# A change to a kernel

A Trainium2 kernel in raw Bass. Each change is traced through the code before it is run; then its result is given, and at the end why.

## The inputs

The reference program's inputs, by name, type and shape:

~~~text
x: float32 [1250, 512]
src: int32 [20000]
dst: int32 [20000]
L0_gnn_W: float32 [512, 512]
L0_gnn_a: float32 [1024, 1]
L0_gnn_base_w: float32 [512, 512]
L0_gnn_spline_w: float32 [512, 512, 8]
L1_gnn_W: float32 [3, 512, 512]
L1_gnn_b: float32 [3, 512]
L1_gnn_gamma: float32 [3, 512]
L1_gnn_beta: float32 [3, 512]
~~~

## The kernel

This version passes the check below. Parts that the changes do not touch are left out, as marked.

~~~python
from contextlib import ExitStack
import concourse.bass as bass
from concourse import mybir
F32 = mybir.dt.float32
F32R = mybir.dt.float32r
F16 = mybir.dt.float16
BF16 = mybir.dt.bfloat16
I32 = mybir.dt.int32
ALU = mybir.AluOpType
ACT = mybir.ActivationFunctionType
AX = mybir.AxisListType.X
P = 128
N = 1250
D = 512
E = 20000
LAYERS = 3
NT = -(-N // P)
NP = NT * P
DC = D // P
NG = 3
G = 418
NGP = NG * G
# ... lines 23 to 26 left out
KS = 5
WIN = P // FINE
STRIPS = NP // STRIP
THR = STRIPS + 2
# ... lines 31 to 42 left out
BUFS = 3
LOTS = CHUNKS // VIS
SPL = 8
KB = SPL + 1
BLK = DC * D
INV_STEP = 2.5
LEAK = 0.2
BEND = 1 - LEAK
# ... lines 51 to 54 left out
TWINS = SPL // 2
TURNS = TWINS * HALVES
# ... lines 57 to 59 left out
YB = 4
SQUARE_BLOCKS = KB
FIRST_TILES = 5
V_STATS = {1: (0, 1), 2: (2,), 5: (5, 6), 6: (7, 8)}
V_DONE = {2: (0, 3), 7: (5, 9)}
# ... lines 65 to 81 stand in the diff
DEG_AT = 256
SLOTS = 2
ERING = 3
# ... lines 85 to 90 left out
LN_TILES = ((0, 6), (6, 10))
MEAN_BANKS = (4, 5, 0)
PIECES = [(c, 0, N) for c in range(DC - 1)] + [(DC - 1, g * G, min((g + 1) * G, N)) for g in range(NG)]
VAR_BANKS = (6, 1)
SUM_BANK = (7, 4, 4)
def build(nc, x, xT, src_flat, dst_flat, WT, a_c, wk, gwT, gvec, outT):
    c16_dram = nc.dram_tensor("c16_scratch", (P, NT, NP), F16, kind="Internal").ap()
    dv_dram = nc.dram_tensor("dv_scratch", (NP,), F32, kind="Internal").ap()
    with ExitStack() as ctx:
        def sem(name):
            return ctx.enter_context(nc.semaphore(name))
        base = 16512
        used = {}
        def at(name, col, shape, dt):
            size = 1
            for s in shape:
                size *= s
            size = size * (2 if dt in (F16, BF16) else 4)
            used[name] = (col, col + -(-size // 4))
            return nc.alloc_sbuf_tensor_at(name, [P, *shape], dt, offset=base + 4 * col)
        Z1, Z2, Z3, Z4, Z5 = 0, 12800, 31232, 36352, 50432
        AT = at("AT", Z1, [SLOTS, 2, NT, HALF], F16)
        SHIFTED = at("SHIFTED", Z1 + 5120, [NP], F32)
# ... lines 114 to 133 stand in the diff
        WKh = at("WKh", Z2, [2 * KB - 2, 2, BLK // 2], F16)
        WK0 = at("WK0", Z4 + 9304, [2, 2, BLK // 2], F16)
        GWH = at("GWH", Z2, [DC, D], F32R)
        XH = at("XH", Z2 + 2048, [DC, NP], F32R)
        XL = at("XL", Z2 + 7168, [DC, NP], F32R)
        GSQ = at("GSQ", Z2 + 16384, [BLK], F16)
        GSQ1 = at("GSQ1", Z2 + 12288, [BLK], F16)
        GWf = at("GWf", Z4 + 11520, [DC, D], F32)
        GWL = at("GWL", Z2 + 16384, [DC, D], F32R)
        hx = at("hx", Z3, [NT, D], F32)
# ... lines 144 to 146 left out
        AGG = at("AGG", Z3, [DC, NGP], F32)
        Z = at("Z", Z3, [DC, NGP], F32)
        hH = at("hH", Z4, [NT, D], F16)
        hL = at("hL", Z4 + 11520, [NT, D], F16)
        OR = at("OR", Z4 + 5120, [BUFS, VIS, P], F16)
        OM = at("OM", Z4 + 8192, [BUFS, VIS, MOV], F16)
# ... lines 153 to 172 left out
        def small(name, shape, dt=F32):
            h = at(name, z5[0], shape, dt)
            z5[0] = -(-used[name][1] // 8) * 8
            return h
        ident = small("ident", [P])
        ones = small("ones", [P])
        ident16 = small("ident16", [P], F16)
        ones16 = small("ones16", [P], F16)
        iota = small("iota", [WIDE], F16)
        chunk = small("chunk", [KS])
        koff = small("koff", [STEPS])
        later = small("later", [P], F16)
        ctl = small("ctl", [1], I32)
        flag = small("flag", [4])
        acol = small("acol", [2 * DC])
        cen = small("cen", [SPL])
# ... lines 189 to 198 stand in the diff
        gpar = small("gpar", [3, LAYERS, DC])
        bnz = small("bnz", [NG, 6])
        bnm = small("bnm", [2])
        bnc = small("bnc", [4, DC])
        wsi = small("wsi", [2], I32)
        den = small("den", [NT])
        rden = small("rden", [NT])
        bex = small("bex", [NT])
# ... lines 207 to 227 left out
        LOW = at("LOW", dvb_at, [NP], F32)
# ... lines 229 to 236 left out
        bank = ctx.enter_context(nc.psum_tensor("bank", [P, 8, 512], F32))
        bank16 = bank[:, :, :].rearrange("p b c -> p (b c)").bitcast(F16).rearrange("p (b c) -> p b c", b=8)
        pads_set = sem("pads_set")
        consts_set = sem("consts_set")
# ... lines 241 to 263 left out
        rises_set = sem("rises_set")
        rises_done = sem("rises_done")
        ctl_set = sem("ctl_set")
# ... lines 267 to 276 left out
        wa_done = sem("wa_done")
        wa_set = sem("wa_set")
        wa_squared = sem("wa_squared")
        mask_set = sem("mask_set")
# ... lines 281 to 291 stand in the diff
        hi_in = [sem(f"hi_in{q}") for q in range(2 * SLOTS)]
        lo_in = [sem(f"lo_in{q}") for q in range(2 * SLOTS)]
        rows_copied = sem("rows_copied")
        bent = sem("bent")
# ... lines 296 to 312 left out
        h_rows = sem("h_rows")
        h_high = sem("h_high")
        h_low = sem("h_low")
        masked = sem("masked")
        counts_final = sem("counts_final")
        exps = sem("exps")
        att_high = sem("att_high")
        att_low = sem("att_low")
# ... lines 321 to 377 left out
        def down(col):
            return bass.AP(col.tensor, col.offset, [col.ap[0], [0, P]])
        def fours(onehot):
            return onehot.rearrange("p k (a b) -> p k a b", b=FAN)
        def ex(s):
            return EX[:, s % ERING, :]
        def mask_of(s):
            return MSK[:, s % ERING, 0:NP]
        def place(s):
            return s % (2 * SLOTS), 16 * (s // (2 * SLOTS) + 1)
        def turned(s, part):
            return AT[:, s // 2 % SLOTS, part, :, s % 2 * P:(s % 2 + 1) * P]
        def width_of(i):
            t0, t1 = GROUP_TILES[i]
            return min(t1 * P, NGP) - t0 * P
        def columns_of(i, part, j):
            t0 = GROUP_TILES[i][0]
# ... lines 395 to 400 left out
        trow = flat_bank[:, 0:NP]
# ... lines 402 to 421 left out
        def _(sp):
# ... lines 423 to 426 left out
            sp.dma_start(acol[:, :], a_c).then_inc(a_in, 16)
            sp.wait_ge(pads_set, 1)
            sp.dma_start(hx[:, 0:FIRST_TILES, :], x[0:FIRST_TILES * P, :].rearrange("(t p) d -> p t d", p=P)
                         ).then_inc(x_first, 16)
            sp.dma_start(Wt[:, :, :], WT.rearrange("(c p) d -> p c d", p=P)).then_inc(att_in, 16)
            sp.dma_start(hx[:, FIRST_TILES:NT - 1, :], x[FIRST_TILES * P:(NT - 1) * P, :].rearrange("(t p) d -> p t d", p=P)
                         ).then_inc(x_in, 16)
            sp.dma_start(hx[0:TAIL, NT - 1, :], x[(NT - 1) * P:N, :]).then_inc(x_in, 16)
            for i in range(KB):
                if i >= 2:
                    sp.wait_ge(wk_in(i - 2), wk_count(i - 2))
# ... lines 438 to 443 stand in the diff
                    sp.wait_ge(agg_unit, pair_done(s // 2 - SLOTS))
                sp.wait_ge(att_high, s + 1)
                sp.dma_start(turned(s, 0), HL[:, s % 2, 0, :], transpose=True).then_inc(hi_in[q], 16)
                sp.wait_ge(att_low, s + 1)
                sp.dma_start(turned(s, 1), HL[:, s % 2, 1, :], transpose=True).then_inc(lo_in[q], 16)
                for t in range(2 * s, min(2 * s + 2, NT)):
                    sp.dma_start(c16_dram[:, t, :], C16[:, t, :]).then_inc(c16_out, 16)
            sp.wait_ge(agg_unit, DC * len(GROUP_TILES))
            sp.dma_start(XT[:, :, 0:N], xT.rearrange("(c p) n -> p c n", p=P)).then_inc(xT_in, 16)
            for l in range(LAYERS):
                if l > 0:
                    sp.wait_ge(gw_low, l)
                    sp.wait_ge(gw_squares, l)
                sp.dma_start(GWf[:, :, :], gwT[l].rearrange("(c p) o -> p c o", p=P)).then_inc(gw_in, 16)
                if l == 0:
                    sp.wait_ge(dvc_set, 1)
                    with nc.allow_non_contiguous_dma(reason="a column of each tile of nodes"):
                        sp.dma_start(bass.AP(dv_dram.tensor, 0, [[1, P], [P, NT]]), dvc[:, :]).then_inc(dv_out, 16)
                    sp.wait_ge(dv_out, 16)
                    sp.dma_start(dvb[:, :], bass.AP(dv_dram.tensor, 0, [[0, P], [1, NP]])).then_inc(dvb_set, 16)
                    sp.wait_ge(k_used, NG * UNITS + RING)
                    sp.wait_ge(c16_out, 16 * NT)
                    sp.dma_start(C16[:, :, :], c16_dram).then_inc(c16_in, 16)
            for i, (c, n0, n1) in enumerate(PIECES):
                sp.wait_ge(out_set, i + 1)
                sp.dma_start(outT[c * P:(c + 1) * P, n0:n1], Z[:, c, n0:n1]).then_inc(stored, 16)
            sp.wait_ge(stored, 16 * len(PIECES))
        @block.gpsimd
        def _(pool):
            nc.gpsimd.memset(hx[:, NT - 1, :], 0.0).then_inc(pads_set, 1)
# ... lines 474 to 481 left out
            nc.gpsimd.iota(koff[:, :], pattern=[[WIDE, STEPS]], base=0, channel_multiplier=0,
                           allow_small_or_imprecise_dtypes=True).then_inc(consts_set, 1)
            nc.gpsimd.memset(ident[:, :], 0.0)
            pool.drain()
            nc.gpsimd.affine_select(out=ident[:, :], in_=ident[:, :], compare_op=ALU.not_equal, fill=1.0, base=0,
# ... lines 487 to 495 stand in the diff
            def split_weights(l):
                pool.wait_ge(gw_high, l + 1)
                nc.gpsimd.tensor_tensor(GWL[:, :, :], GWf[:, :, :], GWH[:, :, :].bitcast(F32), ALU.subtract
# ... lines 499 to 503 left out
            nc.gpsimd.memset(XH[:, :, N:NP].bitcast(F32), 0.0).then_inc(xpads_zero, 1)
            pool.wait_ge(k_used, (NG - 1) * UNITS + RING + XL_FREE)
            nc.gpsimd.memset(XL[:, :, N:NP].bitcast(F32), 0.0).then_inc(xpads_zero, 1)
            pool.wait_ge(c16_in, 16)
            for t in range(NT):
                d = C16[:, t, t * P:(t + 1) * P]
                nc.gpsimd.tensor_tensor(d, d, ident16[:, :], ALU.add).then_inc(cf_set, 1)
# ... lines 511 to 514 left out
        def _(act):
# ... lines 516 to 519 left out
            nc.scalar.copy(s16[:, :, :], sT[:, :, :]).then_inc(s16_set, 1)
            def rows_fanned(i):
                k0, k1 = SLOT_SETS[i]
                act.wait_ge(split_done, i + 1)
                nc.scalar.copy(rwin[:, k0:k1, :], wide(rI[:, k0:k1], FAN)).then_inc(rwin_set, 1)
            def copy_group(n):
# ... lines 526 to 528 left out
                dst = C16[:, :, n * VIS * STRIP:(n + 1) * VIS * STRIP].rearrange("p j (b w) -> p j b w", b=2)
                nc.scalar.copy(dst, src).then_inc(sub_copied, 1)
            def statistics(t):
                if t < FIRST_TILES:
# ... lines 533 to 543 stand in the diff
                act.wait_ge(x_stats, i + 1)
                nc.scalar.activation(lnr[:, 0, t0:t1], mvx[:, t0:t1, 1:2].rearrange("p t k -> p (t k)"), ACT.Sqrt,
                                     bias=tiny[:, 1:2])
                nc.scalar.activation(lnr[:, 0, t1:t2], mv[:, 2, t1:t2], ACT.Sqrt, bias=tiny[:, 1:2], scale=1.0 / D
                                     ).then_inc(ln_rowstd, 1)
            def activations(t):
# ... lines 550 to 588 stand in the diff
            rows_fanned(1)
            for n in range(GROUPS):
# ... lines 591 to 598 left out
                    roots(0, *V_DONE[2], FIRST_TILES)
                if n == ROOTS_B:
# ... lines 601 to 623 stand in the diff
                    q, full = place(s - 2)
                    act.wait_ge(hi_in[q], full)
                nc.scalar.mul(HL[:, s % 2, 0, :], ex(s), rden[:, s:s + 1]).then_inc(att_high, 1)
            def aggregated(i, k0, k1):
                t0 = GROUP_TILES[i][0] * P
                for k in range(k0, k1):
                    act.wait_ge(agg_unit, DC * i + k + 1)
                    nc.scalar.mul(AGG[:, k, t0:t0 + width_of(i)], sums_of(i, k), 1.0 / WEIGHT_SCALE).then_inc(agg_out, 1)
            def weights_high(u):
                act.wait_ge(wscale_set, 1)
# ... lines 634 to 644 stand in the diff
                    aggregated(OUT_AFTER[s - 1], 2, DC)
                if s in OUT_AFTER:
# ... lines 647 to 649 left out
            nc.scalar.activation(mv[:, 1, 0:1], tiny[:, 0:1], ACT.Silu)
# ... lines 651 to 654 left out
            def middle(n):
# ... lines 656 to 658 left out
                nc.scalar.activation(as_half(kr[:, n % 3, :]), agg_half(g, h), ACT.Abs, bias=cen[:, j:j + 1],
                                     scale=INV_STEP).then_inc(k_far, 1)
            def nearest(n):
                act.wait_ge(k_far, n + 1)
                nc.scalar.activation(kr[:, n % 3, :], kr[:, n % 3, :], ACT.Abs, bias=cen[:, 4:5]).then_inc(k_near, 1)
# ... lines 664 to 765 left out
            def deviations(i):
                t = slice(*LN_TILES[i])
                act.wait_ge(ln_var, i + 1)
                nc.scalar.activation(rsd[:, t], bank[:, VAR_BANKS[i], 0:t.stop - t.start], ACT.Sqrt, bias=tiny[:, 1:2],
                                     scale=1.0 / D).then_inc(ln_std, 1)
# ... lines 771 to 798 left out
            for l in range(LAYERS):
# ... lines 800 to 803 left out
                if not last:
                    act.wait_ge(gw_in, 16 * (l + 2))
                    act.wait_ge(y_done, (l + 1) * NT)
                    nc.scalar.copy(GWH[:, :, :], GWf[:, :, :]).then_inc(gw_high, 1)
                    gw_squared(l + 1, GSQ1)
                for c in range(DC):
                    act.wait_ge(bn_var, l * DC + (c + 1))
                    nc.scalar.activation(bnc[:, 2, c:c + 1], bnm[:, 1:2], ACT.Sqrt, bias=tiny[:, 1:2]).then_inc(bn_std, 1)
                    act.wait_ge(bn_set, l * DC + (c + 1))
                    for k, n0, n1 in (PIECES if last else [(c, 0, NGP)]):
                        if k == c:
                            nc.scalar.activation(Z[:, c, n0:n1], Z[:, c, n0:n1], ACT.Relu, bias=bnc[:, 1, c:c + 1],
                                                 scale=bnc[:, 0, c:c + 1]).then_inc(relu_set, 1)
                    if not last:
                        act.wait_ge(relu_set, l * DC + (c + 1))
                        nc.scalar.copy(XH[:, c, 0:N], Z[:, c, 0:N]).then_inc(x_high, 1)
        @block.vector
        def _(dve):
            V = nc.vector
            V.memset(ones[:, :], 1.0)
            V.memset(ones16[:, :], 1.0)
            V.memset(later[:, :], 1.0)
# ... lines 826 to 832 stand in the diff
            dve.drain()
            V.memset(wsc[:, :], 0.0).then_inc(consts2_set, 1)
            for i, (free, n) in enumerate(((g_onehots_used, 2), (g_copied, 1), (k_used, RING),
# ... lines 836 to 842 left out
            dve.wait_ge(consts_set, 1)
            for k in range(KS):
                V.tensor_scalar(BF[:, k, :], thr[:, :], dF[:, k:k + 1], None, ALU.is_gt).then_inc(firsts_in, 1)
            V.tensor_copy(d16[:, :, :], dT[:, :, :]).then_inc(d16_set, 1)
# ... lines 847 to 877 left out
            def row_moments(t0, t1):
                dve.drain()
                for t in range(t0, t1):
                    ins = V.bn_aggr(mvx[:, t, :], bnx[:, t, :])
                ins.then_inc(x_stats, 1)
            def row_scales(i, t0, t1, t2):
# ... lines 884 to 888 left out
                V.tensor_tensor(lnr[:, 1, t1:t2], mv[:, 1, t1:t2], lnr[:, 0, t1:t2], ALU.mult).then_inc(ln_rows, 1)
            def block_squares():
                dve.wait_ge(sq_done, 1)
                V.tensor_tensor_reduce(out=JSD[:, :], in0=ident[:, :], in1=bank[:, 3, 0:P], scale=1.0, scalar=0.0,
                                       op0=ALU.mult, op1=ALU.add, accum_out=wss[:, 0:1]).then_inc(sq_read, 1)
            def order_check():
                V.tensor_tensor(drise[:, :, :], dT[:, :, 1:FINE + 1], dT[:, :, 0:FINE], ALU.subtract)
                V.tensor_tensor(rises[0:1, :], first16[0:1, 1:STRIPS + 1], first16[0:1, 0:STRIPS], ALU.subtract)
                dve.drain()
                V.tensor_scalar(flat2(jrise[:, :, :]), flat2(drise[:, :, :]), 0.0, None, ALU.is_lt, ALU.add,
                                accum_out=flag[:, 0:1])
                V.tensor_scalar(rises[0:1, :], rises[0:1, :], float(WIN - 1), None, ALU.is_gt, ALU.add,
                                accum_out=flag[0:1, 1:2]).then_inc(rises_set, 1)
            def order_flag():
                dve.wait_ge(rises_done, 1)
# ... lines 904 to 915 stand in the diff
                    dve.wait_ge(sub_counted, n - BUFS + 1)
                if n in (0, 4):
# ... lines 918 to 933 left out
                if n == SCALES_A:
                    row_scales(0, *V_DONE[2], FIRST_TILES)
# ... lines 936 to 947 stand in the diff
                V.tensor_scalar(rI[:, 0:CHUNKS], sI[:, 0:CHUNKS], P - 1, None, ALU.bitwise_and)
                V.tensor_scalar(jI[:, 0:CHUNKS], sI[:, 0:CHUNKS], 7, None, ALU.arith_shift_right)
                dve.drain()
                V.tensor_copy(rall[:, :, :], wide(rI[:, 0:CHUNKS], FAN))
                V.scalar_tensor_tensor(kall[:, :], bank[:, 6, 0:CHUNKS], float(NT), jI[:, 0:CHUNKS], ALU.mult, ALU.add)
                dve.drain()
                with dve.Fori(0, STEPS) as n:
                    dve.drain()
                    V.tensor_scalar(kcur[:, :, :], wide(kall[:, :], FAN), koff[:, bass.ds(n, 1)], None, ALU.subtract
# ... lines 957 to 966 left out
                    V.tensor_copy(C16[:, :, bass.ds(n * SUB, SUB)], bank[:, 4, 0:WIDE].rearrange("p (d j) -> p j d", j=NT)
                                  ).then_inc(g_copied, 1)
                dve.wait_ge(g_copied, 1 + STEPS)
            V.memset(junk[:, 0:1], 0.0).then_inc(counts_final, 1)
# ... lines 971 to 977 stand in the diff
                                       op0=ALU.mult, op1=ALU.max, accum_out=mx[:, 0, s:s + 1]).then_inc(masked, 1)
# ... lines 979 to 991 stand in the diff
                                       ).then_inc(att_set, 1)
                dve.wait_ge(att_set, s + 1)
                V.tensor_scalar(den[:, s:s + 1], den[:, s:s + 1], 1e-30, 1.0 / WEIGHT_SCALE, ALU.max, ALU.mult)
                dve.drain()
                V.reciprocal(rden[:, s:s + 1], den[:, s:s + 1]).then_inc(inv_set, 1)
            def attention_low(s):
# ... lines 998 to 1000 left out
                    dve.wait_ge(lo_in[q], full)
                V.scalar_tensor_tensor(HL[:, s % 2, 1, :], ex(s), rden[:, s:s + 1], HL[:, s % 2, 0, :], ALU.mult, ALU.subtract
# ... lines 1003 to 1010 stand in the diff
                dve.drain()
                V.tensor_scalar(wsi[:, 0:1], wsc[:, 1:2].bitcast(I32), 23, None, ALU.arith_shift_right)
                dve.drain()
                V.tensor_scalar(wsi[:, 1:2], wsi[:, 0:1], 125, None, ALU.subtract)
# ... lines 1015 to 1017 left out
                V.tensor_scalar(wsi[:, 1:2], wsi[:, 0:1], -1, 141, ALU.mult, ALU.add)
# ... lines 1019 to 1022 left out
            def weights_low(m):
                dve.wait_ge(wk_high, m + 1)
                V.scalar_tensor_tensor(weights(m)[:, 1, :], raw_weights(m), wsc[:, 0:1], weights(m)[:, 0, :],
                                       ALU.mult, ALU.subtract).then_inc(wk_low, 1)
# ... lines 1027 to 1031 left out
            def cube_inner(n):
                V.tensor_tensor(kb[:, n % 2, :], kr[:, n % 3, :], kb[:, n % 2, :], ALU.mult).then_inc(k_cube, 1)
# ... lines 1034 to 1042 left out
            def silu_low(g, h):
# ... lines 1044 to 1046 left out
                V.tensor_tensor(flat(slot[:, 1, :, :]), ks(i)[:, :], flat(slot[:, 0, :, :]), ALU.subtract).then_inc(k_low, 1)
            def turn_low(n):
                i = turn_item(n)
                dve.wait_ge(k_high, i + 1)
                V.tensor_tensor(kh[n % 2][:, 1, :], ks(i)[:, :], kh[n % 2][:, 0, :], ALU.subtract).then_inc(k_low, 1)
            def both(u):
                return BHL[:, u % RING, :, :, :].rearrange("p i c n -> p i (c n)")
            def upper(n):
# ... lines 1055 to 1058 left out
                mask = bass.AP(km[:, :].tensor, km[:, :].offset, [km[:, :].ap[0], [0, 2], km[:, :].ap[1]])
                V.tensor_tensor(both(u), kh[n % 2], mask, ALU.mult).then_inc(k_upper, 1)
            def lower(n):
# ... lines 1062 to 1064 left out
                V.tensor_tensor(both(u + 1), kh[n % 2], both(u), ALU.subtract).then_inc(k_lower, 1)
            def copied(g):
                dve.wait_ge(k_used, g * UNITS + (UNITS + RING))
                dve.wait_ge(xT_in, 16)
                dve.wait_ge(xpad_set, 1)
                for c in range(DC):
# ... lines 1071 to 1079 stand in the diff
            attention(1)
            attention_low(0)
            attention_low(1)
# ... lines 1083 to 1125 left out
            def input_bounds():
# ... lines 1127 to 1134 left out
                for l in range(1, LAYERS):
                    ins = V.scalar_tensor_tensor(gsx[:, l, 1:2], gxw[:, l - 1, 0:1], float(NGP), gxw[:, l - 1, 1:2],
# ... lines 1137 to 1294 left out
        def _(pe):
            mm = nc.tensor.matmul
            pe.wait_ge(consts2_set, 1)
            pe.wait_ge(firsts_in, 1)
            for k in range(KS):
                pe.wait_ge(firsts_in, k + 1)
                ins = mm(bank[:, 3, 0:THR], (later if k == 0 else ones16)[:, :], BF[:, k, :], start=(k == 0),
                         stop=(k == KS - 1))
            ins.then_inc(firsts_done, 1)
            for i, (k0, k1) in enumerate(SLOT_SETS):
                for k in range(KS):
# ... lines 1306 to 1308 left out
                    ins = mm(bank[:, (1, 3)[i], k0:k1], s16[:, k, :], Sel[:, k, k0:k1], start=(k == 0), stop=(k == KS - 1))
# ... lines 1310 to 1312 left out
                for k in range(KS):
                    ins = mm(bank[:, (0, 2)[i], k0:k1], d16[:, k, :], Sel[:, k, k0:k1], start=False, stop=(k == KS - 1))
                ins.then_inc(keys_done, 1)
            def count(n):
                for v in range(VIS):
                    out = bank[:, 4 + 2 * (n % 2) + v // PER_BANK, v % PER_BANK * MOV:(v % PER_BANK + 1) * MOV]
                    ins = mm(out, OR[:, n % BUFS, v, :], OM[:, n % BUFS, v, :], start=True, stop=True)
                ins.then_inc(sub_counted, 1)
            def vectors(d):
# ... lines 1322 to 1325 left out
                for c in range(DC):
                    ins = mm(bank[:, 2, WA_AT + 2 * d:WA_AT + 2 * d + 2], Wt[:, c, d * P:(d + 1) * P], ab[:, :, c],
                             start=(c == 0), stop=(c == DC - 1))
                if d == DC - 1:
                    ins.then_inc(wa_done, 1)
            def block_squares(i):
                pe.wait_ge(wk_in(i), wk_count(i))
                top = WKf[:, i, :].bitcast(BF16).rearrange("p (n k) -> p n k", k=2)[:, :, 1]
                for q in range(BLK // P):
                    part = top[:, q * P:(q + 1) * P]
                    ins = mm(bank[:, 3, 0:P], part, part, start=(i == 0 and q == 0),
                             stop=(i == SQUARE_BLOCKS - 1 and q == BLK // P - 1))
                if i == SQUARE_BLOCKS - 1:
                    ins.then_inc(sq_done, 1)
# ... lines 1340 to 1370 stand in the diff
                    pe.wait_ge(sub_copied, n - 1)
                count(n)
                for d in VECTORS_AT.get(n, ()):
                    vectors(d)
                if n == BOUND_AT:
                    vector_norm()
# ... lines 1377 to 1393 stand in the diff
                pe.wait_ge(sub_copied, GROUPS)
                for k in range(KS):
                    for c0, part in ((k * FINE, d16), (CHUNKS + k * FINE, s16)):
                        ins = mm(bank[:, 6, c0:c0 + FINE], part[:, k, :], ident16[:, 0:P:WIN], start=True, stop=True)
                ins.then_inc(g_keys, 1)
                window = bank[:, 4, 0:WIDE]
                with pe.Fori(0, STEPS) as n:
                    pe.wait_ge(g_copied, n + 1)
                    mm(window, later[0:1, :], iota[0:1, :], start=True, stop=False)
                    with pe.Fori(0, LOTS // 2) as q:
                        for i in range(2):
                            pe.wait_ge(g_onehots, n * LOTS + q * 2 + (i + 1))
                            for v in range(VIS):
                                ins = mm(window, OR[:, i, v, :], OMW[:, i, v, :], start=False, stop=False)
                            ins.then_inc(g_onehots_used, 1)
                    mm(window, later[0:1, :], iota[0:1, :], start=False, stop=True).then_inc(g_counted, 1)
                pe.wait_ge(g_copied, 1 + STEPS)
            pe.wait_ge(sub_copied, GROUPS)
            pe.wait_ge(consts_set, 2)
            def degrees():
                for t in range(NT):
                    for s in range(NT):
                        ins = mm(bank[:, 3, DEG_AT + t:DEG_AT + t + 1], C16[:, s, t * P:(t + 1) * P], ones16[:, 0:1],
                                 start=(s == 0), stop=(s == NT - 1))
                ins.then_inc(degs_done, 1)
# ... lines 1419 to 1421 left out
            def attend(i, k):
                out = sums_of(i, k)
                t0, t1 = GROUP_TILES[i]
# ... lines 1425 to 1433 left out
                for j in range(NT):
                    ins = mm(out, hH[:, j, k * P:(k + 1) * P], columns_of(i, 1, j), start=False, stop=(j == NT - 1))
# ... lines 1436 to 1448 left out
            def variances(i):
                pe.wait_ge(ln_sqadded, i + 2)
                t0, t1 = LN_TILES[i]
                for t in range(t0, t1):
                    ins = mm(bank[:, VAR_BANKS[i], t - t0:t - t0 + 1], LNS[:, t * P:(t + 1) * P], ones[:, 0:1],
# ... lines 1454 to 1586 left out
~~~

## The check

Each version is built for the chip and then run in the instruction-level simulator with its race detector on. The run must end, and the outputs must be finite and agree with the reference within bounds. A version can fail by a data race, a semaphore race, a deadlock, NaN or inf, wrong values, a read of memory that it has not written, or a refusal by the build. The simulator fills memory that was never written with NaN and refuses most reads of bytes that still belong to an earlier tile. The race detector takes semaphore waits and drains, with what follows from them, as order. Queue order serves between TensorE's matmuls and transposes, except in the row-tile case below; on another engine it does not order a compute instruction's write after an earlier compute instruction's read, whatever the distance. It also counts as data races, when nothing orders them, two engines on one PSUM bank and 32-partition quadrant, reads included; two matmuls from different row tiles of one tiling mode into one bank and quadrant; and two Pool instructions in which different Q7 cores both read or both write the same 16 partitions, the cores being counted from each operand's start partition. A wait on an engine's compute instruction covers its earlier compute instructions. Most reads of SBUF or PSUM bytes last written under another tensor's name are refused, padding included.

## Change 1, to the kernel above

~~~diff
--- before.py
+++ after.py
@@ -65,17 +65,20 @@
 S_STATS = {0: 4, 6: 9}
 VECTORS_AT = {1: (0, 1), 2: (2, 3)}
 VECTORS_OUT, BOUND_AT = 3, 4
-BOUND = 1.02
+UNIT = 64.0
+SHIFT = 1480.0
 ORDER, ORDER_SUM, ORDER_FLAG = 3, 5, 6
 ROOTS_A, ROOTS_B = 2, 8
-SCALES_A, SCALES_B = 4, 10
-TURN_AT = (5, 6, 8, 9, 11, 12, 14, 15, 16, 17)
-COLS = 4
-ROW_AT, ST_AT, WA_AT, NORM_AT = 256, 384, 448, 460
-ROUND_AT = 2
+SCALES_A, SCALES_B = 4, 9
+H_AT = (5, 6, 7, 8, 9, 11, 12, 13, 14, 15)
+ROWS_IN = (11, 16, 18)
+COLS_IN = (12, 17, 19)
+H_SETS = ((0, 4), (4, 8), (8, 10))
+ST_AT, WA_AT, NORM_AT = 384, 448, 460
 GROUP_TILES = ((0, 2), (2, 4), (4, 6), (6, 8), (8, 10))
 OUT_AFTER = {3: 0, 5: 1, 7: 2}
-ROWS_AT = (11, 17)
+ROWS_AT = (13, 18)
+OWN_MASKS = 2
 SCALE_STEP, SQUARES_STEP = 6, 4
 WEIGHTS_AT = {7: 0, 8: 1}
 AGG_NEEDED = (2, 4, 5)
@@ -114,20 +117,21 @@
         OMW = at("OMW", Z1, [2, VIS, WIDE], F16)
         C16 = at("C16", Z1 + 6400, [NT, NP], F16)
         Wt = at("Wt", Z1, [DC, D], F32)
-        hT = at("hT", Z1 + 2048, [2, DC, P], F32)
-        wcol = at("wcol", Z1 + 3072, [DC, COLS], F32)
-        wjunk = at("wjunk", Z1 + 3104, [DC], F32)
-        wsum = at("wsum", Z1 + 3112, [1], F32)
-        bnx = at("bnx", Z1 + 3120, [NT, 6], F32)
-        mvx = at("mvx", Z1 + 3184, [NT, 2], F32)
-        d16 = at("d16", Z1 + 3328, [KS, P], F16)
-        s16 = at("s16", Z1 + 3648, [KS, P], F16)
-        JST = at("JST", Z1 + 4096, [2, D], F16)
+        hT = at("hT", Z1, [2, DC, NP], F16)
+        bnx = at("bnx", Z1 + 6144, [NT, 6], F32)
+        mvx = at("mvx", Z1 + 6208, [NT, 2], F32)
+        wraw = at("wraw", Z1 + 6232, [DC, 2], F32)
+        wjunk = at("wjunk", Z1 + 6240, [DC, 2], F32)
+        wsum = at("wsum", Z1 + 6248, [1], F32)
+        wunit = at("wunit", Z1 + 6256, [DC, 2], F32)
+        wsplit = at("wsplit", Z1 + 6264, [3, DC, 2], F16)
+        d16 = at("d16", Z4 + 10752, [KS, P], F16)
+        s16 = at("s16", Z4 + 11072, [KS, P], F16)
+        JST = at("JST", Z4 + 10496, [D], F16)
         BF = at("BF", Z1 + 4608, [KS, THR], F16)
         thr = at("thr", Z1 + 5416, [THR], F16)
         negs = at("negs", Z1 + 5584, [STRIPS], F16)
         first16 = at("first16", Z1 + 5744, [THR], F16)
-        strow = at("strow", Z4 + 10496, [2, P], F32)
         XT = at("XT", Z1, [DC, NGP], F32)
         LNS = at("LNS", Z1 + 5024, [NP], F32)
         WKf = at("WKf", Z2, [KB, BLK], F32)
@@ -189,10 +193,11 @@
         tiny = small("tiny", [2])
         mv = small("mv", [3, NT])
         lnr = small("lnr", [2, NT])
-        st = small("st", [NT, COLS])
+        st = small("st", [NT, 2])
+        sbend = small("sbend", [NT])
         mx = small("mx", [3, NT])
         wss = small("wss", [1])
-        bnd = small("bnd", [2])
+        bnd = small("bnd", [5])
         near = small("near", [NT])
         wsc = small("wsc", [4])
         dvc = small("dvc", [NT])
@@ -281,11 +286,11 @@
         wa_norm = sem("wa_norm")
         bound_in = sem("bound_in")
         bound_set = sem("bound_set")
-        h_turned = sem("h_turned")
-        h_cols = sem("h_cols")
-        strow_done = sem("strow_done")
-        strow_set = sem("strow_set")
-        st_done = sem("st_done")
+        hT_in = [sem(f"hT_in{b}") for b in range(len(H_SETS))]
+        wn_set = sem("wn_set")
+        rows_in = sem("rows_in")
+        cols_in = sem("cols_in")
+        sbend_set = sem("sbend_set")
         st_set = sem("st_set")
         sq_done = sem("sq_done")
         sq_read = sem("sq_read")
@@ -438,6 +443,13 @@
                 sp.dma_start(WKf[:, i, :].rearrange("p (c o) -> p c o", c=DC),
                              wk[i * D:(i + 1) * D, :].rearrange("(c p) o -> p c o", p=P)).then_inc(wk_in(i), 16)
             sp.dma_start(gpar[:, :, :, :], gvec).then_inc(gpar_in, 16)
+            sp.wait_ge(wa_done, 1)
+            for b, (t0, t1) in enumerate(H_SETS):
+                for t in range(t0, t1):
+                    sp.wait_ge(h_high, t + 1)
+                    sp.dma_start(hT[:, 0, :, t * P:(t + 1) * P], hH[:, t, :], transpose=True).then_inc(hT_in[b], 16)
+                    sp.wait_ge(h_low, t + 1)
+                    sp.dma_start(hT[:, 1, :, t * P:(t + 1) * P], hL[:, t, :], transpose=True).then_inc(hT_in[b], 16)
             for s in range(NT):
                 q, _ = place(s)
                 if s // 2 >= SLOTS:
@@ -487,9 +499,6 @@
                                     pattern=[[-1, P]], channel_multiplier=1)
             pool.drain()
             nc.gpsimd.tensor_copy(ident16[:, :], ident[:, :]).then_inc(consts_set, 1)
-            for t in range(NT):
-                pool.wait_ge(h_high, t + 1)
-                nc.gpsimd.tensor_tensor(hL[:, t, :], hx[:, t, :], hH[:, t, :], ALU.subtract).then_inc(h_low, 1)
             pool.wait_ge(agg_unit, DC * len(GROUP_TILES))
             nc.gpsimd.memset(XT[:, :, N:NGP], 0.0).then_inc(xpad_set, 1)
             nc.gpsimd.memset(LNS[:, NGP:NP], 0.0).then_inc(xpad_set, 1)
@@ -533,11 +542,11 @@
                     act.wait_ge(x_first, 16)
                 else:
                     act.wait_ge(x_in, 32)
-                nc.scalar.activation(JST[:, 0, :], hx[:, t, :], ACT.Identity, accum_out=mv[:, 0, t:t + 1])
+                nc.scalar.activation(JST[:, :], hx[:, t, :], ACT.Identity, accum_out=mv[:, 0, t:t + 1])
                 act.drain()
                 nc.scalar.mul(mv[:, 1, t:t + 1], mv[:, 0, t:t + 1], -1.0 / D)
                 act.drain()
-                nc.scalar.activation(JST[:, 1, :], hx[:, t, :], ACT.Square, bias=mv[:, 1, t:t + 1],
+                nc.scalar.activation(JST[:, :], hx[:, t, :], ACT.Square, bias=mv[:, 1, t:t + 1],
                                      accum_out=mv[:, 2, t:t + 1])
                 act.drain()
             def roots(i, t0, t1, t2):
@@ -550,39 +559,28 @@
                 act.wait_ge(ln_rows, 1 if t < FIRST_TILES else 2)
                 nc.scalar.activation(hx[:, t, :], hx[:, t, :], ACT.Relu, bias=lnr[:, 1, t:t + 1],
                                      scale=lnr[:, 0, t:t + 1]).then_inc(h_rows, 1)
-            def turned(t):
-                act.wait_ge(h_turned, t + 1)
-                if t >= 2:
-                    act.wait_ge(strow_done, t - 1)
-                nc.scalar.copy(hT[:, t % 2, :, :], bank[:, 3, :]).then_inc(h_cols, 1)
-            def dots(t):
-                act.wait_ge(strow_done, t + 1)
-                if t >= 2:
-                    act.wait_ge(st_done, t - 1)
-                nc.scalar.copy(strow[0:COLS, t % 2, :], bank[0:COLS, 2, ROW_AT:ROW_AT + P]).then_inc(strow_set, 1)
+            def rounded(t):
+                act.wait_ge(h_rows, t + 1)
+                nc.scalar.copy(hH[:, t, :], hx[:, t, :]).then_inc(h_high, 1)
             def columns_out():
-                act.wait_ge(st_done, NT)
-                nc.scalar.copy(st[:, :, :].rearrange("p t k -> p (t k)"), bank[:, 2, ST_AT:ST_AT + NT * COLS]
+                act.wait_ge(cols_in, len(H_SETS))
+                nc.scalar.copy(st[:, :, :].rearrange("p t k -> p (t k)"), bank[:, 2, ST_AT:ST_AT + NT * 2]
                                ).then_inc(st_set, 1)
             def vectors():
                 act.wait_ge(wa_done, 1)
                 both = bank[:, 2, WA_AT:WA_AT + 2 * DC].rearrange("p (c k) -> p c k", k=2)
-                nc.scalar.copy(wcol[:, :, 0:2], both)
-                nc.scalar.mul(wcol[:, :, 2:3], both[:, :, 0:1], BEND)
-                nc.scalar.mul(wcol[:, :, 3:4], both[:, :, 0:1], -BEND).then_inc(wa_set, 1)
-                act.wait_ge(wa_set, 1)
-                nc.scalar.activation(wjunk[:, :], wcol[:, :, 1:2].rearrange("p c k -> p (c k)"), ACT.Square,
-                                     accum_out=wsum[:, 0:1]).then_inc(wa_squared, 1)
+                nc.scalar.copy(wraw[:, :, :], both).then_inc(wa_set, 1)
+                nc.scalar.activation(wjunk[:, :, :].rearrange("p c k -> p (c k)"), bank[:, 2, WA_AT:WA_AT + 2 * DC],
+                                     ACT.Square, accum_out=wsum[:, 0:1]).then_inc(wa_squared, 1)
             def vector_bound():
                 act.wait_ge(wa_norm, 1)
                 nc.scalar.activation(bnd[:, 0:1], bank[:, 2, NORM_AT:NORM_AT + 1], ACT.Sqrt, bias=tiny[:, 0:1],
-                                     scale=BOUND * D).then_inc(bound_in, 1)
+                                     scale=1.0 / (UNIT * UNIT)).then_inc(bound_in, 1)
             def rows_low(b):
                 c0, c1 = b * 512, min((b + 1) * 512, NP)
-                act.wait_ge(st_done, c1 // P)
+                act.wait_ge(rows_in, b + 1)
                 act.wait_ge(rises_set, 1)
-                act.wait_ge(bound_in, 1)
-                nc.scalar.activation(SHIFTED[:, c0:c1], trow[:, c0:c1], ACT.Identity, bias=bnd[:, 0:1])
+                nc.scalar.activation(SHIFTED[:, c0:c1], trow[:, c0:c1], ACT.Identity, bias=cen[:, 7:8])
                 nc.scalar.mul(LOW[:, c0:c1], trow[:, c0:c1], LEAK).then_inc(rows_copied, 1)
             rows_fanned(0)
             statistics(3)
@@ -601,23 +599,18 @@
                     roots(1, *V_DONE[7], NT)
                     nc.scalar.activation(mv[:, 0, 0:1], tiny[:, 0:1], ACT.Exp)
                 for t in range(NT):
-                    if n == TURN_AT[t]:
-                        turned(t)
-                for t in range(NT):
-                    if n == TURN_AT[t] + 1:
-                        dots(t)
-                for t in range(NT):
-                    if n == TURN_AT[t] - 1:
+                    if n == H_AT[t]:
                         activations(t)
+                        rounded(t)
                 for b in range(2):
                     if n == ROWS_AT[b]:
                         rows_low(b)
+            rows_low(2)
             columns_out()
-            rows_low(2)
             def exponential(s):
                 act.wait_ge(bent, s + 1)
                 act.wait_ge(exp_bias, s + 1)
-                nc.scalar.activation(ex(s), ex(s), ACT.Exp, bias=bex[:, s:s + 1]).then_inc(exps, 1)
+                nc.scalar.activation(ex(s), ex(s), ACT.Exp, bias=bex[:, s:s + 1], scale=bnd[:, 0:1]).then_inc(exps, 1)
             def weight_high(s):
                 act.wait_ge(inv_set, s + 1)
                 if s >= 2:
@@ -634,11 +627,20 @@
                 if u >= 2:
                     act.wait_ge(wk_low, u - 1)
                 nc.scalar.mul(weights(u)[:, 0, :], raw_weights(u), wsc[:, 0:1]).then_inc(wk_high, 1)
+            def mask(s):
+                act.wait_ge(counts_final, 1)
+                act.wait_ge(mask_set, s)
+                if s >= ERING:
+                    act.wait_ge(att_low, s - ERING + 1)
+                nc.scalar.activation(mask_of(s), C16[:, s, :], ACT.Sign).then_inc(mask_set, 1)
             exponential(0)
             exponential(1)
+            mask(2)
             weight_high(0)
             for s in range(1, NT):
                 weight_high(s)
+                if s + 2 < NT:
+                    mask(s + 2)
                 if s + 1 < NT:
                     exponential(s + 1)
                 if s - 1 in OUT_AFTER:
@@ -826,7 +828,7 @@
             V.memset(flag[:, :], 0.0)
             dve.drain()
             V.memset(later[0:1, :], 0.0)
-            for k, v in enumerate([1.5 - j for j in range(TWINS)] + [-2.0, 2.0, 1.0]):
+            for k, v in enumerate([1.5 - j for j in range(TWINS)] + [-2.0, 2.0, 1.0, SHIFT]):
                 V.memset(cen[:, k:k + 1], v)
             V.memset(tiny[:, 0:1], 1e-30)
             V.memset(tiny[:, 1:2], EPS)
@@ -904,12 +906,23 @@
                 V.tensor_tensor(flag[0:1, 2:3], bank[0:1, 0, 0:1], flag[0:1, 1:2], ALU.add)
                 dve.drain()
                 V.tensor_copy(ctl[0:1, :], flag[0:1, 2:3]).then_inc(ctl_set, 1)
-            def rounded(t):
-                dve.wait_ge(h_rows, t + 1)
-                V.tensor_copy(hH[:, t, :], hx[:, t, :]).then_inc(h_high, 1)
+            def low_half(t):
+                dve.wait_ge(h_high, t + 1)
+                V.tensor_tensor(hL[:, t, :], hx[:, t, :], hH[:, t, :], ALU.subtract).then_inc(h_low, 1)
             def bounds():
                 dve.wait_ge(bound_in, 1)
-                V.tensor_scalar(bnd[:, 1:2], bnd[:, 0:1], LEAK, None, ALU.mult).then_inc(bound_set, 1)
+                V.reciprocal(bnd[:, 1:2], bnd[:, 0:1])
+                V.tensor_scalar(bnd[:, 2:3], bnd[:, 0:1], -1.0, None, ALU.mult)
+                V.tensor_scalar(bnd[:, 3:4], bnd[:, 0:1], -LEAK, None, ALU.mult)
+                V.tensor_scalar(bnd[:, 4:5], bnd[:, 0:1], LEAK * SHIFT, None, ALU.mult)
+                V.memset(wsplit[:, 2, :, :], 0.0)
+                dve.wait_ge(wa_set, 1)
+                dve.drain()
+                V.tensor_scalar(wunit[:, :, :], wraw[:, :, :], bnd[:, 1:2], None, ALU.mult)
+                dve.drain()
+                V.tensor_copy(wsplit[:, 0, :, :], wunit[:, :, :])
+                dve.drain()
+                V.tensor_tensor(wsplit[:, 1, :, :], wunit[:, :, :], wsplit[:, 0, :, :], ALU.subtract).then_inc(wn_set, 1)
             split(0)
             for n in range(GROUPS):
                 if n >= BUFS:
@@ -936,12 +949,13 @@
                 if n == SCALES_B:
                     row_scales(1, *V_DONE[7], NT)
                 for t in range(NT):
-                    if n == TURN_AT[t] + ROUND_AT:
-                        rounded(t)
+                    if n == H_AT[t] + 1:
+                        low_half(t)
             dve.wait_ge(ctl_set, 1)
             bad = dve.value_load(ctl[0:1, 0:1], min_val=0, max_val=1 << 20)
             with dve.If(bad > 0):
                 dve.wait_ge(sub_copied, GROUPS)
+                dve.wait_ge(cols_in, len(H_SETS))
                 dve.wait_ge(g_keys, 1)
                 V.tensor_copy(sI[:, 0:CHUNKS], bank[:, 6, CHUNKS:2 * CHUNKS])
                 dve.drain()
@@ -971,7 +985,8 @@
             def largest(s):
                 if s >= ERING:
                     dve.wait_ge(att_low, s - ERING + 1)
-                V.tensor_scalar(mask_of(s), C16[:, s, :], 1.0, None, ALU.min).then_inc(mask_set, 1)
+                if s < OWN_MASKS:
+                    V.tensor_scalar(mask_of(s), C16[:, s, :], 1.0, None, ALU.min).then_inc(mask_set, 1)
                 dve.wait_ge(rows_copied, 3)
                 dve.wait_ge(mask_set, s + 1)
                 V.tensor_tensor_reduce(out=mask_of(s), in0=mask_of(s), in1=SHIFTED[:, :], scale=1.0, scalar=0.0,
@@ -979,13 +994,13 @@
             def bias_column(s):
                 t = slice(s, s + 1)
                 dve.wait_ge(masked, s + 1)
-                V.scalar_tensor_tensor(mx[:, 1, t], mx[:, 0, t], -1.0, near[:, t], ALU.mult, ALU.add)
-                V.scalar_tensor_tensor(mx[:, 2, t], mx[:, 0, t], -LEAK, bnd[:, 1:2], ALU.mult, ALU.add)
+                V.scalar_tensor_tensor(mx[:, 1, t], mx[:, 0, t], bnd[:, 2:3], near[:, t], ALU.mult, ALU.add)
+                V.scalar_tensor_tensor(mx[:, 2, t], mx[:, 0, t], bnd[:, 3:4], bnd[:, 4:5], ALU.mult, ALU.add)
                 dve.drain()
                 V.tensor_tensor(bex[:, t], mx[:, 1, t], mx[:, 2, t], ALU.min).then_inc(exp_bias, 1)
             def bent_row(s):
                 dve.wait_ge(masked, s + 1)
-                V.scalar_tensor_tensor(ex(s), trow, st[:, s, 2:3], LOW[:, :], ALU.add, ALU.max).then_inc(bent, 1)
+                V.scalar_tensor_tensor(ex(s), trow, sbend[:, s:s + 1], LOW[:, :], ALU.add, ALU.max).then_inc(bent, 1)
             def attention(s):
                 dve.wait_ge(exps, s + 1)
                 V.scalar_tensor_tensor(ex(s), ex(s), 2.0, C16[:, s, :], ALU.min, ALU.mult, accum_out=den[:, s:s + 1]
@@ -1003,8 +1018,6 @@
                                        ).then_inc(att_low, 1)
             dve.wait_ge(sub_counted, GROUPS)
             dve.wait_ge(sub_copied, GROUPS)
-            dve.wait_ge(st_done, NT)
-            dve.wait_ge(st_set, 1)
             def weight_scale():
                 dve.wait_ge(sumsq_done, 1)
                 V.tensor_scalar(wsc[:, 1:2], bank[:, 3, 0:1], 1e-30, None, ALU.add)
@@ -1071,9 +1084,19 @@
                     xc = XT[:, c, g * G:(g + 1) * G]
                     ins = V.scalar_tensor_tensor(xc, bank[:, 4 * (g % 2) + c, 0:G], wsc[:, 1:2], xc, ALU.mult, ALU.add)
                 ins.then_inc(kan_copied, 1)
-            V.tensor_scalar(near[:, :], st[:, :, 3:4].rearrange("p t k -> p (t k)"), bnd[:, 0:1], None, ALU.add)
+            def source_columns():
+                dve.wait_ge(st_set, 1)
+                V.tensor_tensor(sbend[:, :], st[:, :, 0:1].rearrange("p t k -> p (t k)"),
+                                st[:, :, 1:2].rearrange("p t k -> p (t k)"), ALU.add)
+                dve.drain()
+                V.tensor_scalar(sbend[:, :], sbend[:, :], BEND, None, ALU.mult)
+                dve.drain()
+                V.tensor_scalar(near[:, :], sbend[:, :], SHIFT, bnd[:, 2:3], ALU.subtract, ALU.mult).then_inc(sbend_set, 1)
+                dve.wait_ge(sbend_set, 1)
             for s in range(2):
                 largest(s)
+                if s == 0:
+                    source_columns()
                 bent_row(s)
                 bias_column(s)
             attention(0)
@@ -1340,31 +1363,23 @@
             def vector_norm():
                 pe.wait_ge(wa_squared, 1)
                 mm(bank[:, 2, NORM_AT:NORM_AT + 1], ones[:, :], wsum[:, 0:1], start=True, stop=True).then_inc(wa_norm, 1)
-            def turn(t):
-                pe.wait_ge(h_rows, t + 1)
-                pe.wait_ge(consts_set, 2)
-                if t >= 1:
-                    pe.wait_ge(h_cols, t)
+            def rows(b):
+                t0, t1 = H_SETS[b]
+                pe.wait_ge(hT_in[b], 32 * (t1 - t0))
+                pe.wait_ge(wn_set, 1)
                 for c in range(DC):
-                    ins = nc.tensor.transpose(bank[:, 3, c * P:(c + 1) * P], hx[:, t, c * P:(c + 1) * P], ident[:, :])
-                ins.then_inc(h_turned, 1)
-            def dots(t):
-                pe.wait_ge(h_cols, t + 1)
-                pe.wait_ge(wa_set, 1)
-                if t >= 1:
-                    pe.wait_ge(strow_set, t)
-                else:
-                    pe.wait_ge(bound_in, 1)
-                for c in range(DC):
-                    ins = mm(bank[0:COLS, 2, ROW_AT:ROW_AT + P], wcol[:, c, :], hT[:, t % 2, c, :], start=(c == 0),
-                             stop=(c == DC - 1))
-                ins.then_inc(strow_done, 1)
-            def row_spread(t):
-                pe.wait_ge(strow_set, t + 1)
-                row = strow[0:COLS, t % 2, :]
-                mm(bank[:, 2, ST_AT + t * COLS:ST_AT + (t + 1) * COLS], row, ident[0:COLS, 0:COLS], start=True, stop=True)
-                mm(bank[:, t // 4, t % 4 * P:(t % 4 + 1) * P], down(ident[0:COLS, 1:2]), row, start=True, stop=True
-                   ).then_inc(st_done, 1)
+                    for i, k in ((0, 0), (1, 0), (0, 1)):
+                        ins = mm(trow[:, t0 * P:t1 * P], down(wsplit[:, i, c, 1:2]), hT[:, k, c, t0 * P:t1 * P],
+                                 start=(c == 0 and i + k == 0), stop=(c == DC - 1 and k == 1))
+                ins.then_inc(rows_in, 1)
+            def cols(b):
+                for t in range(*H_SETS[b]):
+                    for c in range(DC):
+                        for k in range(2):
+                            ins = mm(bank[:, 2, ST_AT + 2 * t:ST_AT + 2 * t + 2], hT[:, k, c, t * P:(t + 1) * P],
+                                     wsplit[:, 0:2 + k:1 + k, c, 0], start=(c == 0 and k == 0),
+                                     stop=(c == DC - 1 and k == 1))
+                ins.then_inc(cols_in, 1)
             for n in range(GROUPS):
                 pe.wait_ge(onehots, n + 1)
                 if n >= 2:
@@ -1377,17 +1392,12 @@
                 if n == ORDER_SUM:
                     pe.wait_ge(rises_set, 1)
                     mm(bank[0:1, 0, 0:1], ones[:, 0:1], flag[:, 0:1], start=True, stop=True).then_inc(rises_done, 1)
-                if n == TURN_AT[0] + 2:
-                    pe.wait_ge(ctl_set, 1)
-                for t in range(NT):
-                    if n == TURN_AT[t] + 2:
-                        row_spread(t)
-                for t in range(NT):
-                    if n == TURN_AT[t]:
-                        turn(t)
-                for t in range(NT):
-                    if n == TURN_AT[t] + 1:
-                        dots(t)
+                for b in range(len(H_SETS)):
+                    if n == ROWS_IN[b]:
+                        pe.wait_ge(ctl_set, 1)
+                        rows(b)
+                    if n == COLS_IN[b]:
+                        cols(b)
             pe.wait_ge(ctl_set, 1)
             bad = pe.value_load(ctl[0:1, 0:1], min_val=0, max_val=1 << 20)
             with pe.If(bad > 0):
~~~

### Trace

1. Hunks in order.
 - Constants: BOUND gives way to UNIT and SHIFT. H_AT, ROWS_IN (11,16,18), COLS_IN (12,17,19) and H_SETS replace TURN_AT. ROWS_AT becomes (13,18), and OWN_MASKS is new.
 - Layout: hT becomes [2,DC,NP] F16 at Z1. bnx, mvx, wraw, wjunk, wsum, wunit and wsplit sit from Z1+6144. d16, s16 and JST move to Z4, and strow goes.
 - Smalls: st has 2 columns, sbend is new, bnd has 5.
 - Semaphores: hT_in[3], wn_set, rows_in, cols_in and sbend_set replace the turn and strow set.
 - SP: 20 DMA transposes into hT after wa_done.
 - Pool: loses its hL loop.
 - ACT: gains rounded and mask, has new vectors and rows_low, and calls `rows_low(2)` before `columns_out()`.
 - DVE: gains low_half, the bounds with wsplit, source_columns, and a cols_in wait in the If.
 - PE: rows(b) into trow (banks 0 to 2), cols(b) into bank 2 from column 384.

2. Sizes in Z1, in 4-byte columns. hT is 2*4*1280*2 = 20480 bytes = 5120 columns, so Z1+0..5120. SHIFTED is 1280 columns, Z1+5120..6400. C16 starts at 6400. bnx is 6144..6204, mvx 6208..6228, wraw 6232..6240, wjunk 6240..6248, wsum 6248, wunit 6256..6264. wsplit is 3*4*2*2 = 48 bytes = 12 columns, 6264..6276. All the small ones lie inside SHIFTED, in its elements 1024..1280. Those are exactly what rows_low(2) writes (c0=1024, c1=1280). Their last readers must be ordered before that write.

3. hT over Wt and BF. Wt is 0..2048, and its readers are the `vectors(d)` matmuls, the last of which increments wa_done at n=2. BF starts at 4608 and is read by the first PE matmuls. SP runs `sp.wait_ge(wa_done, 1)` before the first transpose, and a wait on a PE instruction covers its earlier ones, so both readers are finished.

4. Transposes. Each DMA waits h_high t+1 (ACT) or h_low t+1 (DVE), and is issued from SP only, so it is one stream. The dtype is 2 bytes and the destination is SBUF. Set 0 has 4 tiles, 8 DMAs, 128 counts; rows(0) waits `32 * (t1 - t0)` = 128. Set 2 has 2 tiles and waits 64. Full totals on a separate semaphore per set mean no partial count can pass.

5. Could the group loops deadlock? OR holds 3 buffers in 3072 columns, giving VIS=16. THR fits 322 between BF and thr, so STRIPS=320 and GROUPS=20. Tile 3 is rounded at ACT n=8, has its low half at DVE n=9, and is needed at PE n=11. Tile 7 is ACT 12, DVE 13, PE 16. Tile 9 is ACT 15, DVE 16, PE 18. ACT n=13 waits rows_in 1 (PE 11), and ACT n=18 waits rows_in 2 (PE 16). Each of these waits points to an earlier turn, so they add no cycle.

6. wsplit creation. DVE waits bound_in, takes the reciprocal and memsets part 2 to zero, waits wa_set, drains, writes wunit, drains, writes part 0, drains, writes part 1 and increments wn_set. rows(b) waits `wn_set`. The slice `0:2 + k:1 + k` gives parts 0,1 for k=0 and parts 0,2 for k=1, all written. Every read is of initialised data as long as nobody overwrites it.

7. rows_low(0) and rows_low(1). They write SHIFTED 0..1024, Z1+5120..6144. They read banks 0 and 1 after rows_in 1 and 2. `act.wait_ge(rises_set, 1)` covers first16 at 5744. cols(0) at n=12 and cols(1) at n=17 write bank 2, which these two do not read. They touch neither wsplit nor bank 2.

8. rows_low(2). On ACT, after the loop: `rows_low(2)`, then `columns_out()`. Inside it: `act.wait_ge(rows_in, b + 1)` with value 3, and rises_set. rows_in reaches 3 at the end of rows(2), PE n=18. PE then takes n=19: count(19), then cols(2), with 2*4*2 = 16 matmuls. Does anything on ACT wait for these? They increment only cols_in, to 3, and ACT waits for that in `columns_out`, one call later. The previous order had columns_out first.

9. Could the wait for group 19 cover cols(2)? sub_counted reaches 20 in count(19), which PE issues before cols(2) in the same turn. That completion says nothing of the later matmuls. ACT lines 591 to 598 are left out, but PE signals nothing between cols(2) and the loop's end except cols_in, and ACT's printed wait on that comes afterwards.

10. First consequence, PSUM. rows_low(2) reads `trow[:, 1024:1280]`, which is bank 2 columns 0..256, all four quadrants, twice (Identity and mul). cols(2) writes `bank[:, 2, ST_AT + 2 * t:...]` for t=8,9, bank 2 columns 400..404, on 128 partitions. The Trainium skill's PSUM page says that two engines on one bank and quadrant collide even at disjoint columns, and the hardware does not arbitrate. Nothing orders the pair.

11. Second consequence, SBUF. The first activation writes SHIFTED[:, 1024:1280] = Z1+6144..6400, while cols(2) reads wsplit at Z1+6264..6276 as its moving operand. This is a write against an unordered read. If ACT won, the read would also find bytes under another name, but the absence of order alone is the fault.

12. Remaining places. columns_out waits cols_in 3, then reads st's 20 columns. source_columns waits st_set and drains between dependent ops. near = (sbend - SHIFT) * (-unit), as intended with SHIFT in maxima. The masks: ACT mask(2) waits mask_set 2, from DVE's own two, and mask(s) waits att_low for ring reuse. bias and bent_row follow sbend_set. Z4: JST 10496..10752, d16 10752..11072, s16 11072..11392, below hL at 11520. None of these outranks step 8.

13. Weighing. The missing order between ACT's rows_low(2) and PE's cols(2) exists on every run, in two memories. No deadlock or build refusal was found earlier. The forecast is that the race detector reports a data race, either bank 2 or SHIFTED over wsplit.

Verdict before the run: it fails with a data race (chance of passing: 4 in 100).

### Result

The version failed with a data race.

~~~text
PsumBankConflict: PSUM bank conflict (core 0): Activation READ(bank) and the earlier PE WRITE(bank) both use PSUM bank 2, partitions 0-31, and nothing orders them: the earlier instruction is PE instruction #481 and engine Activation is only synchronized with PE instructions through #465.
Prior Instruction I-3307 :  PE Matmult out=[dt.float32@bank_set+1426:[[4096, 128], [1, 2]]] in=[dt.float16@wsplit_61_set+6:[[24, 128], [16, 2]], dt.float16@hT_54_set+10112:[[10240, 128], [1, 128]]] start_tensor_calc=False stop_tensor_calc=True tile_size=(128, 128) tile_position=(0, 0)  update:S[cols_in]++1
Current Instruction I-498 : ACT Activation wait:S[rises_set]>=1 out=[dt.float32@SHIFTED_50_set+1024:[[1280, 128], [1, 256]]] in=[dt.float32@bank_set+1024:[[4096, 128], [1, 256]], dt.float32@cen_125_set+7:[[8, 128], [1, 1]], 1, 0] func=ActivationFunctionType.Identity 
~~~

## Trying a fix

Steps 8 and 10 found this. Activation's read of `bank` from 1024 is the Identity of `rows_low(2)`; PE #481 writes bank 2 columns 402 and 403, tile 9 of `cols(2)`. The gap from #465 is its 16 matmuls. The repair must order `cols_in` 3 before `rows_low(2)`; this also closes step 11's overwrite of `wsplit`.

~~~diff
--- before.py
+++ after.py
@@ -606,6 +606,6 @@
                     if n == ROWS_AT[b]:
                         rows_low(b)
+            columns_out()
             rows_low(2)
-            columns_out()
             def exponential(s):
                 act.wait_ge(bent, s + 1)
~~~

`columns_out` waits `cols_in` 3, incremented by the last matmul of `cols(2)`, so both the bank 2 writes and the `wsplit` reads are finished before `rows_low(2)` starts. PE reaches `cols(2)` without needing `rows_copied` 3 or `st_set`, so the swap adds no cycle. No semaphore count or space changes. What remains is a second fault that this one hid, for instance in the new masks on ACT or in tensors of left-out lines. Chance of passing: 86 in 100.

The patched version passed the check.

The run confirms that ordering `columns_out()` first removes the report; the patched version was not run on a chip. It cures the fault, and orders `wsplit` too. It gives up the new call order: `rows_low(2)` now also follows the copy into `st`. On printed lines, the PE's `If` reads `ident16` without its own `pe.wait_ge(consts_set, 2)`, another place to mend unless left-out waits cover it; no printed message shows whether a run took that branch.

## Why change 1 failed

The rule is in the check's text and the message: two engines on one PSUM bank and quadrant need an order, disjoint columns included. In the kernel before the change, `columns_out()` waited `st_done` for all tiles ahead of `rows_low(2)`, and `rows_low(2)` itself waited `st_done` 10, which `row_spread` raised only after both of its matmuls. The change swapped the calls and also made `rows_low(2)` wait `rows_in` 3, which PE raises before `cols(2)`; it took both edits to lose the order.

The Trainium skill's PSUM page says a collision raises an error and mostly returns wrong data to readers, so results on a chip are at risk whenever the two overlap in time; no chip run shows how often.

The trace in hindsight. The forecast was right. Step 8 decided it, and step 10 named the bank and the rule. Step 5 is false in one place: `H_AT[7]` is 13, so tile 7 is rounded at ACT 13 and has its low half at DVE 14, not 12 and 13. Both still precede PE 16, so its conclusion stands. The trace also did not remark that removing `turn(t)` took away the PE's wait for `consts_set` 2 ahead of the `If`. Step 9 rested partly on left-out ACT lines, and "synchronized with PE instructions through #465" settles that doubt: ACT's knowledge stops just before `cols(2)`. Step 11's second race, SHIFTED written over `wsplit`, has no report of its own, since the check stopped at the bank; the patched version orders it by the same `cols_in` wait, in `columns_out()`.

To carry over. When a change reorders calls or moves work to a later turn on another engine, find for each access to a PSUM bank what orders it, before or after, against every access by another engine to the same bank and quadrant, at any column. For small tensors lying under a buffer about to be written, find what orders their last accesses before that write.
